# A change to a kernel

A Trainium2 kernel in raw Bass. Each change is traced through the code before it is run; then its result is given, and at the end why.

## The inputs

From the reference program:

~~~python
kernel_name = 'mk_decoder_postln_d1_seqx_r4_3c2bed'
~~~

The reference program's inputs, by name, type and shape:

~~~text
x: float32 [1, 2048, 256]
ctx_1024: float32 [1, 1601, 256]
L0_attn_W_in: float32 [256, 256]
L0_attn_b_in: float32 [256]
L0_attn_log_A: float32 [16, 16]
L0_attn_B_p: float32 [16, 16]
L0_attn_C_p: float32 [16, 16]
L0_attn_W_out: float32 [256, 256]
L0_attn_b_out: float32 [256]
L0_attn_gamma: float32 [256]
L0_attn_beta: float32 [256]
L0_xattn_Wq: float32 [256, 512]
L0_xattn_Wk: float32 [256, 512]
L0_xattn_Wv: float32 [256, 512]
L0_xattn_Wo: float32 [512, 256]
L0_xattn_bo: float32 [256]
L0_ffn_router_w: float32 [16, 256]
L0_ffn_gate_up_proj: float32 [16, 256, 512]
L0_ffn_down_proj: float32 [16, 256, 256]
L0_ffn_shared_gate_w: float32 [1024, 256]
L0_ffn_shared_up_w: float32 [1024, 256]
L0_ffn_shared_down_w: float32 [256, 1024]
~~~

## The kernel

This version passes the check below. Parts that the changes do not touch are left out, as marked.

~~~python
from contextlib import ExitStack
import concourse.bass as bass
from concourse import mybir
F32 = mybir.dt.float32
F32R = mybir.dt.float32r
I32 = mybir.dt.int32
ALU = mybir.AluOpType
ACT = mybir.ActivationFunctionType
AX = mybir.AxisListType
P = 128
S, D = 2048, 256
TILES = S // P
DK = D // P
# ... lines 14 to 21 left out
CHUNKS = S // QC
# ... lines 23 to 26 left out
def before_attention(nc, io, mem):
    K1, K2, V, ident = mem["K1"], mem["K2"], mem["V"], mem["ident"]
    with ExitStack() as ctx:
        def sb(name, shape, dt=F32):
            return ctx.enter_context(nc.sbuf_tensor(name, shape, dt))
        def sem(name):
            return ctx.enter_context(nc.semaphore(name))
        xT = sb("xT", [P, DK, S])
        z = xT[:, :, :].rearrange("p k (a n) -> p (k a) n", n=D)
        state = sb("state", [P, DK, S])
        xring = sb("xring", [P, 2, 4, D])
        w_in = sb("w_in", [P, DK, D])
        w_out = sb("w_out", [P, DK, D])
# ... lines 40 to 54 left out
        x1T, Q1, mxp, nm = mem["x1T"], mem["Q1"][0], mem["mxp"], mem["nm"]
# ... lines 56 to 106 left out
        def _(sp):
# ... lines 108 to 130 left out
            def store_x1b(g):
                sp.wait_ge(g_x1b, g + 1)
                sp.dma_start(io["x1b"].rearrange("(t p) n -> p t n", p=P)[:, 4 * g:4 * g + 4, :],
# ... lines 134 to 147 left out
        def _(pool):
# ... lines 149 to 158 left out
            def xb(g):
                pool.wait_ge(d_xring[g % 2], 16 * (g // 2 + 1))
                for t in range(4):
                    ins = pool.tensor_tensor(xring[:, g % 2, t], xring[:, g % 2, t], rows[:, 2, :], ALU.add)
                    ins.then_inc(g_xb, 1)
            def inverse(n, g, ready, done):
                pool.wait_ge(ready, 4 * (g + 1))
                link(pool.tensor_scalar(ve[:, n, 4 * g:4 * g + 4], mv[:, n, 4 * g:4 * g + 4, 1], EPS, None, ALU.add))
                pool.tensor_tensor(rstd[:, n, 4 * g:4 * g + 4], ve[:, n, 4 * g:4 * g + 4], mhalf[:], ALU.pow
                                   ).then_inc(done, 1)
            def x1b(g):
                pool.wait_ge(p_t, 4 * (g + 1))
                pool.wait_ge(a_x1, 4 * (g + 1))
                for t in range(4 * g, 4 * g + 4):
                    ins = pool.tensor_tensor(z[:, t, :], z[:, t, :], rows[:, 3, :], ALU.add)
                ins.then_inc(g_x1b, 1)
            def first(g):
                inverse(0, g, v_mv1, g_rstd1)
            def second(g):
                inverse(1, g, v_mv2, g_rstd2)
            for step, g in ((xb, 0), (xb, 1), (first, 0), (first, 1), (second, 0), (xb, 2), (first, 2), (second, 1),
                            (xb, 3), (first, 3), (x1b, 0), (second, 2), (x1b, 1), (second, 3), (x1b, 2), (x1b, 3)):
                step(g)
        @block.scalar
        def _(act):
# ... lines 184 to 202 left out
            def transposed(t):
                act.wait_ge(p_t, t + 1)
                if t < QT:
                    act.activation(x1T[:, :, t * P:(t + 1) * P], banks[t % 2][:, 0:D].rearrange("p (k n) -> p k n", k=DK),
# ... lines 207 to 210 left out
                act.activation(x1Tb[:, t % 2], banks[t % 2][:, 0:D].rearrange("p (k n) -> p k n", k=DK),
                               ACT.Copy).then_inc(a_t, 1)
                act.wait_ge(a_t, t + 1)
                act.dma_start(io["x1T"].rearrange("(k p) n -> p k n", p=P)[:, :, t * P:(t + 1) * P],
# ... lines 215 to 228 left out
        def _(dve):
# ... lines 230 to 236 left out
            dve.tensor_tensor(bB[:], cols[:, 0], cols[:, 2], ALU.mult).then_inc(prep, 1)
            dve.tensor_scalar(decay[:, 1], decay[:, 0], 1.0, None, ALU.add).then_inc(prep, 1)
# ... lines 239 to 241 left out
            for k in range(DK):
                dve.tensor_scalar(w_out[:, k], w_out[:, k], cols[:, 3, k:k + 1], None, ALU.mult).then_inc(prep, 1)
            dve.wait_ge(prep, 3)
            for n in range(8):
# ... lines 246 to 250 left out
                dve.tensor_tensor_scan(u, decay[:, 2, e:e + 1].to_broadcast([P, 512]), u,
                                       state[:, e, c * 512 - 1:c * 512] if c else 0.0,
                                       ALU.mult, ALU.add).then_inc(v_scan, 1)
# ... lines 254 to 260 left out
            def norm_a(t):
# ... lines 262 to 264 left out
                dve.tensor_tensor(z[:, t], banks[2 + t % 2][:, 0:D], rows[:, 0, :], ALU.add).then_inc(v_z, 1)
# ... lines 266 to 268 left out
            def norm_b(t):
# ... lines 270 to 272 left out
                link(dve.scalar_tensor_tensor(z[:, t], z[:, t], mv[:, 0, t, 0:1], rows[:, 1, :], ALU.subtract, ALU.mult))
                dve.scalar_tensor_tensor(z[:, t], z[:, t], rstd[:, 0, t:t + 1], xring[:, (t // 4) % 2, t % 4],
                                         ALU.mult, ALU.add).then_inc(v_b, 1)
# ... lines 276 to 278 left out
            def shifts(g):
                dve.wait_ge(g_rstd2, g + 1)
                tiles = slice(4 * g, 4 * g + 4)
                dve.scalar_tensor_tensor(shift[:, tiles], mv[:, 1, tiles, 0], -1.0, rstd[:, 1, tiles], ALU.mult, ALU.mult
# ... lines 283 to 298 left out
        def _(pe):
# ... lines 300 to 312 left out
            def out_proj(t):
# ... lines 314 to 316 left out
                for k in range(DK):
                    mm = pe.matmul(banks[2 + t % 2][:, 0:D], state[:, k, t * P:(t + 1) * P], w_out[:, k, :],
# ... lines 319 to 351 left out
            def query(_):
# ... lines 353 to 355 left out
                for k in range(DK):
                    mm = pe.matmul(banks[2][:], wq0[:, k, :], x1T[:, k, :], start=(k == 0), stop=(k == DK - 1))
# ... lines 358 to 379 left out
def attention(nc, io, mem):
    K1, K2, V, ident = mem["K1"], mem["K2"], mem["V"], mem["ident"]
    x1T, mxp, nm = mem["x1T"], mem["mxp"], mem["nm"]
    with ExitStack() as ctx:
        def sb(name, shape, dt=F32):
            return ctx.enter_context(nc.sbuf_tensor(name, shape, dt))
        def sem(name):
            return ctx.enter_context(nc.semaphore(name))
        wq = sb("wq", [P, DK, HID])
        wo = sb("wo", [P, PAIRS, D])
# ... lines 390 to 440 left out
        def _(sp):
            def queries(F, par, n):
                sp.wait_ge(a_hi, (F + 1) * 2)
                sp.sem_inc(s_free, 1)
                if n:
                    sp.wait_ge(p_qk, SEED + (F - 1) * KT)
                sp.sem_inc(s_free, 1)
                sp.dma_start(Q2[0:DH, par].bitcast(F32), Q1[par][0:DH].bitcast(F32)).then_inc(d_q2[par], 16)
            def maxima(F, par):
                sp.wait_ge(v_mT, F + 1)
                sp.sem_inc(s_free, 1)
# ... lines 452 to 454 left out
            def store(c):
                sp.wait_ge(v_x2, (c + 1) * QT)
                sp.sem_inc(s_free, 1)
                sp.dma_start(io["x2"].rearrange("(t p) n -> p t n", p=P)[:, bass.ds(c * QT, QT), :], x1[:]).then_inc(d_x2, 16)
                sp.sem_inc(s_free, 1)
            def chunk(c, first, last):
                for p in range(PAIRS):
                    F = c * PAIRS + (p + 1)
                    maxima(c * PAIRS + p, p % 2)
                    if not (last and p == PAIRS - 1):
                        queries(F, parity(p), True)
                    if p == PAIRS - 2 and not last:
                        sp.wait_ge(p_q, (c + 1) * PAIRS)
                        sp.sem_inc(s_free, 1)
                        sp.sem_inc(s_free, 1)
                        sp.dma_start(x1T[:], io["x1T"].rearrange("(k p) n -> p k n", p=P)[:, :, bass.ds((c + 1) * QC, QC)]
                                     ).then_inc(d_x1Tc, 16)
                    if p == 1 and not first:
                        store(c - 1)
                        sp.wait_ge(d_x2, c * 16)
                        sp.sem_inc(s_free, 1)
                        sp.dma_start(x1[:], io["x1b"].rearrange("(t p) n -> p t n", p=P)[:, bass.ds(c * QT, QT), :]
# ... lines 477 to 480 left out
            sp.dma_start(x1[:], io["x1b"].rearrange("(t p) n -> p t n", p=P)[:, 0:QT, :]).then_inc(d_x1c, 16)
            chunk(0, True, False)
            with sp.Fori(1, CHUNKS - 1) as c:
# ... lines 484 to 486 left out
        def _(pool):
            pool.sem_inc(g_add, G_ADDS)
# ... lines 489 to 494 left out
            def inverse(c):
                pool.wait_ge(v_mv3, (c + 1) * QT)
                pool.tensor_tensor(ve3[:], mv3[:, :, 1], eps3[:], ALU.add).then_inc(g_link3, 1)
                pool.wait_ge(g_link3, c + 1)
                pool.tensor_tensor(rstd3[:], ve3[:], mhalf3[:], ALU.pow).then_inc(g_rs3, 1)
                pool.wait_ge(g_rs3, c + 1)
            def chunk(c, first, last):
                for p in range(PAIRS):
                    shared = LAST_V if last and p == PAIRS - 1 else ()
                    for n, t in enumerate(t for t in range(2, KT) if t not in shared):
                        if p == 0 and t == KT - 1 and not first:
                            inverse(c - 1)
# ... lines 507 to 515 left out
                        pool.tensor_tensor(accG[0:r], so_far[0:r], probs[0:r, (p * KT + t) % RING], ALU.add).then_inc(g_add, 1)
            chunk(0, True, False)
            with pool.Fori(1, CHUNKS - 1) as c:
# ... lines 519 to 521 left out
        def _(act):
            act.sem_inc(a_probs, 2)
            act.sem_inc(a_av, SEED)
# ... lines 525 to 552 left out
            def chunk(c, first, last):
                for p in range(PAIRS):
                    ahead = not (last and p == PAIRS - 1)
# ... lines 556 to 565 left out
            act.sem_inc(a_hi, 2)
            chunk(0, True, False)
            with act.Fori(1, CHUNKS - 1) as c:
# ... lines 569 to 572 left out
        def _(dve):
            def q_low(F, par):
                for h in range(2):
                    dve.wait_ge(a_hi, F * 2 + (h + 1))
                    ins = dve.tensor_tensor(Q1[par][DH:P, h], mx[par][DH * h:DH * h + DH, :],
                                            Q1[par][0:DH, h].bitcast(F32), ALU.subtract).then_inc(v_lo, 1)
                dve.wait_ge(v_lo, F * 2 + 2)
                dve.sem_inc(v_mx, 1)
# ... lines 581 to 591 left out
            def max_row(F, par):
# ... lines 593 to 595 left out
                dve.sem_inc(v_misc, 1)
            def divide(c, p, i):
# ... lines 598 to 604 left out
                if i == QT - 1:
                    dve.sem_inc(v_misc, 1)
# ... lines 607 to 610 left out
                dve.tensor_tensor(oT[:, p, cols], o_raw[:, cols], rsum[:, cols], ALU.mult).then_inc(v_o, 1)
            def residual(c, i, bank):
# ... lines 613 to 615 left out
                dve.tensor_tensor(x1[:, i], bank[:, (i % 2) * D:(i % 2 + 1) * D], x1[:, i], ALU.add).then_inc(v_r, 1)
# ... lines 617 to 619 left out
                if i % 2:
                    dve.sem_inc(v_misc, 1)
                dve.bn_stats(st6[:, i], x1[:, i]).then_inc(v_link3, 1)
                dve.wait_ge(v_link3, c * QT + (i + 1))
                dve.sem_inc(v_stats, 1)
                dve.bn_aggr(mv3[:, i], st6[:, i]).then_inc(v_mv3, 1)
            def norm(c):
                dve.wait_ge(g_rs3, c + 1)
                for i in range(QT):
                    dve.tensor_scalar(x1[:, i], x1[:, i], mv3[:, i, 0:1], rstd3[:, i:i + 1], ALU.subtract, ALU.mult
                                      ).then_inc(v_x2, 1)
            def first_sum(c, p):
                dve.wait_ge(a_probs, (c * PAIRS + p) * KT + 4)
                dve.wait_ge(g_add, (c * PAIRS + p) * G_ADDS + 1)
                dve.tensor_tensor(accD[:], probs[:, (p * KT) % RING], probs[:, (p * KT + 1) % RING], ALU.add
                                  ).then_inc(v_add, 1)
            def chunk(c, first, last):
                for p in range(PAIRS):
                    ahead = not (last and p == PAIRS - 1)
                    F = c * PAIRS + (p + 1)
                    between = {1: lambda: first_sum(c, p)}
                    if p or not first:
                        before = (c, p - 1) if p else (c - 1, PAIRS - 1)
                        for i, n in enumerate(DIVIDE_AFTER):
                            between[n] = lambda i=i: divide(*before, i)
# ... lines 645 to 650 left out
                    if p == 0 and first:
                        dve.sem_inc(v_misc, 3)
# ... lines 653 to 655 left out
                    else:
                        for n in sorted(between):
                            between[n]()
                        for n, t in enumerate(LAST_V):
# ... lines 660 to 664 left out
                            else:
                                dve.wait_ge(v_add, CHUNKS * PAIRS + n)
                                dve.tensor_tensor(accL[0:r], accL[0:r], place, ALU.add).then_inc(v_add, 1)
            dve.sem_inc(v_o, SEED)
            dve.sem_inc(v_misc, SEED)
            dve.sem_inc(v_lo, 2)
            dve.sem_inc(v_mx, STEP_MX)
            dve.sem_inc(v_nm, 1)
            chunk(0, True, False)
            with dve.Fori(1, CHUNKS - 1) as c:
# ... lines 675 to 681 left out
        def _(pe):
            pe.sem_inc(p_pv, RING)
            for begun in (p_qk, p_sum, p_wo):
                pe.sem_inc(begun, SEED)
            pe.sem_inc(p_q, 1)
            pe.sem_inc(p_mx, STEP_MX - 1)
            def q_proj(pair, par):
                for k in range(DK):
                    mm = pe.matmul(mx[par][:], wq[:, k, pair * P:(pair + 1) * P], x1T[:, k, :],
# ... lines 691 to 730 left out
            def sums(c, p, use, shared=False):
# ... lines 732 to 740 left out
                for acc in parts:
                    for h in range(2):
                        mm = pe.matmul(misc[h * DH:(h + 1) * DH, :], ones[:], acc[:, h * QC:(h + 1) * QC],
                                       start=acc is parts[0], stop=acc is parts[-1])
                mm.then_inc(p_sum, 1)
            def output(c, a):
# ... lines 747 to 749 left out
                for i in (2 * a, 2 * a + 1):
                    for p in range(PAIRS):
                        mm = pe.matmul(misc[:, (i % 2) * D:(i % 2 + 1) * D], oT[:, p, i * P:(i + 1) * P], wo[:, p, :],
                                       start=(p == 0), stop=(p == PAIRS - 1))
                    mm.then_inc(p_wo, 1)
            def last_output(end):
# ... lines 756 to 759 left out
                for i in range(QT):
                    if end:
                        pe.wait_ge(v_o, SEED + (steps - 1) * QT + (i + 1))
                    for p in ((PAIRS - 1,) if end else range(PAIRS - 1)):
                        mm = pe.matmul(mx[i // 2][:, (i % 2) * D:(i % 2 + 1) * D], oT[:, p, i * P:(i + 1) * P], wo[:, p, :],
# ... lines 765 to 767 left out
            def chunk(c, first, last):
                for p in range(PAIRS):
                    ahead = not (last and p == PAIRS - 1)
                    F, pair, par = c * PAIRS + (p + 1), (p + 1) % PAIRS, parity(p)
                    before = (c, p - 1) if p else None if first else (c - 1, PAIRS - 1)
# ... lines 773 to 788 left out
                    if before:
                        values(*before, KT - 1)
                    scores_2(c, p, 0)
                    scores_2(c, p, 1)
                    if before:
                        sums(*before, sum_use(*before))
# ... lines 795 to 806 left out
            with pe.Fori(1, CHUNKS - 1) as c:
                chunk(c, False, False)
            chunk(CHUNKS - 1, False, True)
            values(CHUNKS - 1, PAIRS - 1, KT - 1)
            last_output(False)
            sums(CHUNKS - 1, PAIRS - 1, LAST_SUM_USE, shared=True)
            last_output(True)
EXPERTS, FE = 16, 256
# ... lines 815 to 821 stand in the diff
    with ExitStack() as ctx:
        def sb(name, shape, dt=F32):
# ... lines 824 to 830 stand in the diff
        wu = sb("wu", [P, DK, SF])
# ... lines 832 to 839 stand in the diff
        top = sb("top", [P, TILES])
        esc = sb("esc", [P, 3, TILES])
        work = sb("work", [P, 2, TILES, EXPERTS])
        oneh = sb("oneh", [P, TILES, EXPERTS])
        rev = sb("rev", [P, TILES])
        carry = sb("carry", [P, TILES + 1, EXPERTS])
        nt = sb("nt", [P, EXPERTS])
# ... lines 847 to 854 stand in the diff
        rsl = sb("rsl", [P, 2, QT])
        constl = sb("constl", [P, 2, QT])
        bt = [ctx.enter_context(nc.psum_tensor(f"bt{i}", [P, 512], F32)) for i in range(2)]
        bg = [ctx.enter_context(nc.psum_tensor(f"bg{i}", [P, 512], F32)) for i in range(2)]
        bu = [ctx.enter_context(nc.psum_tensor(f"bu{i}", [P, 512], F32)) for i in range(2)]
        br = ctx.enter_context(nc.psum_tensor("br", [P, 512], F32))
        bp = ctx.enter_context(nc.psum_tensor("bp", [P, 512], F32))
        d_x2i = [sem(f"d_x2i{c}") for c in range(CHUNKS - 1)]
        v_st, v_mvl, g_vel, g_rsl, v_last = sem("v_st"), sem("v_mvl"), sem("g_vel"), sem("g_rsl"), sem("v_last")
        d_gu = [sem(f"d_gu{i}") for i in range(2)]
        d_r, d_wd, d_zero, d_scatter = sem("d_r"), sem("d_wd"), sem("d_zero"), sem("d_scatter")
        g_zero = sem("g_zero")
        p_tr, a_tr, p_lg = sem("p_tr"), sem("a_tr"), sem("p_lg")
# ... lines 868 to 873 stand in the diff
        def _(sp):
            def load_x2(c):
                sp.dma_start(x2[:, c * QT:(c + 1) * QT], io["x2"].rearrange("(t p) n -> p t n", p=P)[:, c * QT:(c + 1) * QT, :]
                             ).then_inc(d_x2i[c], 16)
            load_x2(0)
            for i in range(2):
                half = slice(i * SF // 2, (i + 1) * SF // 2)
                sp.dma_start(wg[:, :, half], io["s_gateT"].rearrange("(k p) n -> p k n", p=P)[:, :, half]).then_inc(d_gu[i], 16)
                sp.dma_start(wu[:, :, half], io["s_upT"].rearrange("(k p) n -> p k n", p=P)[:, :, half]).then_inc(d_gu[i], 16)
                if i == 0:
                    load_x2(1)
                    sp.dma_start(wr[:], io["routerT"].rearrange("(k p) n -> p k n", p=P)).then_inc(d_r, 16)
                    load_x2(2)
            sp.dma_start(grid[:], io["grid"]).then_inc(d_r, 16)
# ... lines 888 to 895 stand in the diff
                             ).then_inc(mem["d_experts"], 16)
# ... lines 897 to 903 stand in the diff
            pool.memset(constl[:, 0], EPS).then_inc(g_vel, 1)
            pool.wait_ge(g_vel, 1)
            pool.memset(constl[:, 1], -0.5).then_inc(g_vel, 1)
            pool.wait_ge(g_vel, 2)
            pool.wait_ge(v_mvl, QT)
            pool.tensor_tensor(rsl[:, 0], mvl[:, :, 1], constl[:, 0], ALU.add).then_inc(g_vel, 1)
            pool.wait_ge(g_vel, 3)
            pool.tensor_tensor(rsl[:, 1], rsl[:, 0], constl[:, 1], ALU.pow).then_inc(g_rsl, 1)
            pool.memset(zero[:], 0.0).then_inc(g_zero, 1)
            pool.wait_ge(g_zero, 1)
            pool.memset(allone[:], 1.0).then_inc(g_zero, 1)
            pool.wait_ge(g_zero, 2)
            pool.memset(onesr[:], 1.0).then_inc(g_zero, 1)
            pool.wait_ge(g_zero, 3)
            pool.memset(carry[:, 0, :], 0.0).then_inc(g_zero, 1)
            pool.wait_ge(g_zero, 4)
# ... lines 920 to 928 stand in the diff
                                        x2s[:, t, :], None).then_inc(d_scatter, 16)
        @block.scalar
        def _(act):
            def copy_transposed(c):
                for t in range(c * QT, (c + 1) * QT):
                    act.wait_ge(p_tr, t + 1)
                    act.activation(x2T[:, :, t * P:(t + 1) * P], bt[t % 2][:, 0:D].rearrange("p (k n) -> p k n", k=DK),
                                   ACT.Copy).then_inc(a_tr, 1)
            def gates(c):
                for f in range(FK):
# ... lines 939 to 944 left out
                    if isinstance(c, int) and f == CHUNKS - 1:
                        act.wait_ge(v_route, 2)
                        act.activation(esc[:, 0], top[:], ACT.Exp, scale=-1.0).then_inc(a_sc, 1)
            copy_transposed(0)
            gates(0)
            with act.Fori(1, CHUNKS) as c:
                gates(c)
        @block.vector
        def _(dve):
            n_route = [0]
            def step(ins):
                n_route[0] += 1
                ins.then_inc(v_route, 1)
                dve.wait_ge(v_route, n_route[0])
            def by_tile(ap):
                return ap.unsqueeze(2).to_broadcast([P, TILES, EXPERTS])
            def by_expert(ap, n=TILES):
                return ap.unsqueeze(1).to_broadcast([P, n, EXPERTS])
# ... lines 963 to 968 stand in the diff
                step(dve.tensor_tensor(work[:, 1], work[:, 0], by_expert(grid[:, GRID_REV:GRID_REV + EXPERTS]), ALU.mult))
                step(dve.tensor_reduce(rev[:], work[:, 1], AX.X, ALU.max))
                dve.tensor_tensor(oneh[:], by_expert(grid[:, GRID_REV:GRID_REV + EXPERTS]), by_tile(rev[:]), ALU.is_equal
                                  ).then_inc(v_oh, 1)
                dve.wait_ge(a_sc, 1)
                dve.tensor_scalar(esc[:, 1], esc[:, 0], 1.0, None, ALU.add).then_inc(v_score, 1)
                dve.wait_ge(v_score, 1)
                dve.reciprocal(esc[:, 2], esc[:, 1]).then_inc(v_score, 1)
            def count():
                dve.wait_ge(p_px, 1)
                dve.wait_ge(g_zero, 4)
                for t in range(TILES):
                    step(dve.tensor_tensor(carry[:, t + 1], bp[:, 256 + t * EXPERTS:256 + (t + 1) * EXPERTS], carry[:, t],
                                           ALU.add))
            def place():
                counts = carry[:, TILES, :].unsqueeze(2).to_broadcast([P, EXPERTS, TILES])
                thresholds = grid[:, GRID_THR:GRID_THR + TILES].unsqueeze(1).to_broadcast([P, EXPERTS, TILES])
                step(dve.tensor_tensor(work[:, 0], counts, thresholds, ALU.is_gt))
                step(dve.tensor_reduce(nt[:], work[:, 0], AX.X, ALU.add))
                step(dve.tensor_tensor_scan(incl[:], onesr[:], nt[:], 0.0, ALU.mult, ALU.add))
                step(dve.tensor_tensor(off[:, 0], incl[:], nt[:], ALU.subtract))
                step(dve.tensor_scalar(off[:, 1], off[:, 0], float(P), None, ALU.mult))
                step(dve.tensor_tensor(work[:, 0], bp[:, 0:256].rearrange("p (t n) -> p t n", n=EXPERTS),
                                       carry[:, 0:TILES, :], ALU.add))
                step(dve.tensor_tensor(work[:, 1], work[:, 0], by_expert(off[:, 1]), ALU.add))
                step(dve.tensor_tensor(work[:, 0], work[:, 1], oneh[:], ALU.mult))
# ... lines 995 to 1002 stand in the diff
            def hidden(c, f):
                dve.wait_ge(a_silu, c * FK + (f + 1))
                dve.tensor_tensor(hT[:, f], silu[:, f % 2], bu[f % 2][:], ALU.mult).then_inc(v_h, 1)
            def residual(c):
                for i in range(QT):
                    dve.wait_ge(p_dn, c * QT + (i + 1))
                    t = c * QT + i
                    xx = x2[:, t] if isinstance(t, int) else x2[:, bass.ds(t, 1), :].squeeze(1)
                    dve.tensor_tensor(xx, bt[i % 2][:, 0:D], xx, ALU.add).then_inc(v_base, 1)
# ... lines 1012 to 1017 left out
            for i in range(QT):
                dve.tensor_scalar(x2[:, TILES - QT + i], mem["x1"][:, i], mvl[:, i, 0:1], rsl[:, 1, i:i + 1],
                                  ALU.subtract, ALU.mult).then_inc(v_last, 1)
# ... lines 1021 to 1026 left out
            dve.wait_ge(g_x2s, TILES)
            residual(0)
            with dve.Fori(1, CHUNKS) as c:
# ... lines 1030 to 1033 left out
        def _(pe):
            def logits(t):
                pe.wait_ge(a_tr, t + 1)
                for k in range(DK):
                    mm = pe.matmul(br[:, t * EXPERTS:(t + 1) * EXPERTS], x2T[:, k, t * P:(t + 1) * P], wr[:, k, :],
# ... lines 1039 to 1041 left out
            def transposes(c):
# ... lines 1043 to 1046 left out
                for t in range(c * QT, (c + 1) * QT):
                    if t >= 2:
                        pe.wait_ge(a_tr, t - 1)
                    for k in range(DK):
                        mm = pe.transpose(bt[t % 2][:, k * P:(k + 1) * P], x2[:, t, k * P:(k + 1) * P], ident[:])
                    mm.then_inc(p_tr, 1)
            def gate_up(c, f):
                cols = slice(c * 512, (c + 1) * 512) if isinstance(c, int) else bass.ds(c * 512, 512)
# ... lines 1055 to 1061 left out
            def down(c):
                pe.wait_ge(v_h, (c + 1) * FK)
                for i in range(QT):
                    if i >= 2 or not isinstance(c, int):
                        pe.wait_ge(v_base, c * QT + max(i - 1, 0))
                    for f in range(FK):
                        mm = pe.matmul(bt[i % 2][:, 0:D], hT[:, f, i * P:(i + 1) * P], wd[:, f, :],
                                       start=(f == 0), stop=(f == FK - 1))
                    mm.then_inc(p_dn, 1)
# ... lines 1071 to 1086 left out
                    pe.matmul(bp[:, 0:256], upper[:], oneh[:].rearrange("p t n -> p (t n)"), start=True, stop=True)
                    pe.matmul(bp[:, 256:512], allone[:], oneh[:].rearrange("p t n -> p (t n)"), start=True, stop=True
                              ).then_inc(p_px, 1)
            pe.wait_ge(d_wd, 16)
            down(0)
            with pe.Fori(1, CHUNKS) as c:
                for f in range(FK):
# ... lines 1094 to 1099 stand in the diff
    with ExitStack() as ctx:
        def sb(name, shape, dt=F32):
# ... lines 1102 to 1113 stand in the diff
        ve4 = sb("ve4", [P, TILES])
        rstd4 = sb("rstd4", [P, TILES])
        shift4 = sb("shift4", [P, TILES])
        mhalf4 = sb("mhalf4", [P, 4])
        eps4 = sb("eps4", [P, 4])
        bx = [ctx.enter_context(nc.psum_tensor(f"bx{i}", [P, 512], F32)) for i in range(2)]
        bgu = [ctx.enter_context(nc.psum_tensor(f"bgu{i}", [P, 512], F32)) for i in range(2)]
        bh = [ctx.enter_context(nc.psum_tensor(f"bh{i}", [P, 512], F32)) for i in range(2)]
        by = [ctx.enter_context(nc.psum_tensor(f"by{i}", [P, 512], F32)) for i in range(2)]
        d_xs = [sem(f"d_xs{i}") for i in range(UNROLL)]
        d_y = [sem(f"d_y{i}") for i in range(UNROLL)]
# ... lines 1125 to 1131 stand in the diff
        v_st4, a_out = sem("v_st4"), sem("a_out")
        block = ctx.enter_context(nc.Block())
        @block.sync
        def _(sp):
            xs_rows = io["sorted_x"].rearrange("(t p) n -> p t n", p=P)
            def load(j, r):
# ... lines 1138 to 1150 stand in the diff
                sp.dma_start(out_rows[:, 4 * g:4 * g + 4, :], base[:, 4 * g:4 * g + 4, :]).then_inc(d_out, 16)
            sp.wait_ge(d_out, 16 * TILES // 4)
        @block.gpsimd
        def _(pool):
            pool.memset(mhalf4[:], -0.5).then_inc(g_c4, 1)
# ... lines 1156 to 1186 stand in the diff
            def copy_x(j, r):
                act.wait_ge(p_x, j + 1)
                act.activation(xsT[:, r], bx[r % 2][:, 0:D], ACT.Copy).then_inc(a_x, 1)
            def gate(j, r):
                act.wait_ge(p_e, j + 1)
                act.activation(sil[:, r], bgu[r % 2][:, 0:FE], ACT.Silu).then_inc(a_s, 1)
# ... lines 1193 to 1203 stand in the diff
            for t in range(TILES):
                if t % 4 == 0:
                    act.wait_ge(v_shift, t // 4 + 1)
                act.activation(base[:, t], base[:, t], ACT.Identity, bias=shift4[:, t:t + 1], scale=rstd4[:, t:t + 1]
                               ).then_inc(a_out, 1)
        @block.vector
        def _(dve):
            def product(j, r):
                dve.wait_ge(a_s, j + 1)
                dve.tensor_tensor(h[:, r], sil[:, r], bgu[r % 2][:, FE:2 * FE], ALU.mult).then_inc(v_hh, 1)
            def copy_h(j, r):
                dve.wait_ge(p_h, j + 1)
                dve.tensor_copy(hTt[:, r], bh[r % 2][:, 0:FE]).then_inc(v_hT, 1)
            def copy_y(j, r, stored):
# ... lines 1218 to 1241 stand in the diff
                    dve.bn_stats(st7[:, t - 1], base[:, t - 1]).then_inc(v_st4, 1)
                if 2 <= t <= TILES + 1:
                    dve.wait_ge(v_st4, t - 1)
                    dve.bn_aggr(mv4[:, t - 2], st7[:, t - 2]).then_inc(v_mv4, 1)
                if t >= 9 and t % 4 == 1:
                    g = (t - 9) // 4
                    dve.wait_ge(g_r4, g + 1)
                    dve.scalar_tensor_tensor(shift4[:, 4 * g:4 * g + 4], mv4[:, 4 * g:4 * g + 4, 0], -1.0,
                                             rstd4[:, 4 * g:4 * g + 4], ALU.mult, ALU.mult).then_inc(v_shift, 1)
        @block.tensor
        def _(pe):
            def expert_of(j):
                return pe.value_load(te[0:1, bass.ds(j, 1)], min_val=0, max_val=EXPERTS - 1)
            def transpose_x(j, r, landed):
# ... lines 1256 to 1258 left out
                for k in range(DK):
                    mm = pe.transpose(bx[r % 2][:, k * P:(k + 1) * P], xs[:, r, k * P:(k + 1) * P], ident[:])
                mm.then_inc(p_x, 1)
            def gate_up(j, r, e):
                pe.wait_ge(a_x, j + 1)
                for k in range(DK):
                    mm = pe.matmul(bgu[r % 2][:], xsT[:, r, k * P:(k + 1) * P],
                                   w_gate_up[:, bass.ds(e * DK + k, 1), :].squeeze(1), start=(k == 0), stop=(k == DK - 1))
                mm.then_inc(p_e, 1)
            def transpose_h(j, r):
                pe.wait_ge(v_hh, j + 1)
                if not (isinstance(j, int) and j < 2):
                    pe.wait_ge(v_hT, j - 1)
                for k in range(DK):
                    mm = pe.transpose(bh[r % 2][:, k * P:(k + 1) * P], h[:, r, k * P:(k + 1) * P], ident[:])
                mm.then_inc(p_h, 1)
            def down(j, r):
                e = expert_of(j)
                pe.wait_ge(v_hT, j + 1)
                if not (isinstance(j, int) and j < 2):
                    pe.wait_ge(v_y, j - 1)
                for k in range(DK):
                    mm = pe.matmul(by[r % 2][:, 0:D], hTt[:, r, k * P:(k + 1) * P],
                                   w_down[:, bass.ds(e * DK + k, 1), :].squeeze(1), start=(k == 0), stop=(k == DK - 1))
                mm.then_inc(p_y, 1)
            def slot(j, n, i):
                r0, r1, r2 = n, (n + 1) % UNROLL, (n + 2) % UNROLL
                e = expert_of(j)
                if not (isinstance(j, int) and j == ETILES - 1):
                    transpose_x(j + 1, r2, (i + 1 + (n + 2) // UNROLL) * 16)
                transpose_h(j - 1, r0)
                gate_up(j, r1, e)
                down(j - 1, r0)
            transpose_x(0, 0, 16)
            transpose_x(1, 1, 16)
            pe.wait_ge(mem["d_experts"], 16 * 2 * EXPERTS // 4)
# ... lines 1295 to 1308 stand in the diff
        x1 = outer.enter_context(nc.sbuf_tensor("x1", [P, QT, D], F32))
        with ExitStack() as ctx:
            mem = {"ident": ident, "x1": x1}
            for name, shape, dt in (("K1", [P, HEADS, KEYS_PAD], F32R), ("K2", [P, HEADS, KEYS_PAD], F32R),
                                    ("V", [P, KT, HID], F32),
                                    ("x1T", [P, DK, QC], F32),
                                    ("mxp", [P, 2, TILE_U, len(KC)], F32),
                                    ("nm", [P, 2, TILE_U], F32)):
                mem[name] = ctx.enter_context(nc.sbuf_tensor(name, shape, dt))
            mem["Q1"] = [ctx.enter_context(nc.sbuf_tensor("Q1a", [P, 2, QC], F32R))]
            before_attention(nc, io, mem)
            if stages > 1:
                attention(nc, io, mem)
        if stages > 2:
            mem = {"ident": ident, "x1": x1, "d_experts": outer.enter_context(nc.semaphore("d_experts"))}
            for name, shape, dt in (("x2", [P, TILES, D], F32),
# ... lines 1325 to 1335 stand in the diff
           L0_ffn_shared_up_w, L0_ffn_shared_down_w):
    import numpy as np
    import concourse.bacc as bacc
    from concourse.bass_utils import run_bass_kernel_spmd
    ctx_rows = ctx_1024[0]
    host = {
        "x": x[0], "xT": x[0].T, "ctxT": np.concatenate([ctx_rows, ctx_rows[-1:]]).T,
        "w_inT": L0_attn_W_in.T, "w_outT": L0_attn_W_out.T,
        "cols": np.stack([np.reshape(a, (DK, P)) for a in (L0_attn_b_in, L0_attn_log_A, L0_attn_B_p, L0_attn_C_p)]
                         ).transpose(2, 0, 1),
        "b_out": L0_attn_b_out, "gamma": L0_attn_gamma, "beta": L0_attn_beta, "bo": L0_xattn_bo,
        "wq": L0_xattn_Wq, "wk": L0_xattn_Wk, "wv": L0_xattn_Wv, "wo": L0_xattn_Wo,
# ... lines 1348 to 1355 stand in the diff
    for name, a in host.items():
        a = np.ascontiguousarray(a)
        arrays["in_" + name] = a
        io[name] = nc.dram_tensor("in_" + name, a.shape, mybir.dt.from_np(a.dtype), kind="ExternalInput").ap()
    for name, shape in _SCRATCH.items():
        io[name] = nc.dram_tensor("scratch_" + name, shape, F32, kind="Internal").ap()
    io["out"] = nc.dram_tensor("out_0", (S, D), F32, kind="ExternalOutput").ap()
    program(nc, io)
    r = run_bass_kernel_spmd(nc, [arrays], core_ids=[0])
    return r.results[0]["out_0"].reshape(1, S, D)
~~~

## The check

Each version is built for the chip and then run in the instruction-level simulator with its race detector on. The run must end, and the outputs must be finite and agree with the reference within bounds. A version can fail by a data race, a semaphore race, a deadlock, NaN or inf, wrong values, a read of memory that it has not written, or a refusal by the build. The simulator fills memory that was never written with NaN and refuses most reads of bytes that still belong to an earlier tile. The race detector takes semaphore waits and drains, with what follows from them, as order. Queue order serves between TensorE's matmuls and transposes, except in the row-tile case below; on another engine it does not order a compute instruction's write after an earlier compute instruction's read, whatever the distance. It also counts as data races, when nothing orders them, two engines on one PSUM bank and 32-partition quadrant, reads included; two matmuls from different row tiles of one tiling mode into one bank and quadrant; and two Pool instructions in which different Q7 cores both read or both write the same 16 partitions, the cores being counted from each operand's start partition. A wait on an engine's compute instruction covers its earlier compute instructions. Most reads of SBUF or PSUM bytes last written under another tensor's name are refused, padding included.

## Change 1, to the kernel above

~~~diff
--- before.py
+++ after.py
@@ -815,7 +815,10 @@
 SF = 1024
 FK = SF // P
 ETILES = TILES + EXPERTS - 1
-GRID_REV, GRID_THR, GRID_J = 0, EXPERTS, EXPERTS + TILES
+GRID_REV, GRID_THR, GRID_J, GRID_ID = 0, EXPERTS, EXPERTS + TILES, EXPERTS + TILES + ETILES
+GRID = GRID_ID + TILES
+ROW = D + 1
+ZT = 4
 def route_and_share(nc, io, mem):
     x2, pos, te, ident = mem["x2"], mem["pos"], mem["te"], mem["ident"]
     w_gate_up, w_down = mem["w_gate_up"], mem["w_down"]
@@ -824,7 +827,7 @@
             return ctx.enter_context(nc.sbuf_tensor(name, shape, dt))
         def sem(name):
             return ctx.enter_context(nc.semaphore(name))
-        x2s = sb("x2s", [P, TILES, D])
+        x2s = sb("x2s", [P, TILES, ROW])
         x2T = sb("x2T", [P, DK, S])
         wr = sb("wr", [P, DK, EXPERTS])
         wg = sb("wg", [P, DK, SF])
@@ -832,8 +835,8 @@
         wd = sb("wd", [P, FK, D])
         upper = sb("upper", [P, P])
         allone = sb("allone", [P, P])
-        grid = sb("grid", [P, EXPERTS + TILES + 2 * TILES])
-        zero = sb("zero", [P, 4, D])
+        grid = sb("grid", [P, GRID])
+        zero = sb("zero", [P, ZT, ROW])
         silu = sb("silu", [P, 2, 512])
         hT = sb("hT", [P, FK, 512])
         lg = sb("lg", [P, TILES, EXPERTS])
@@ -847,8 +850,8 @@
         incl = sb("incl", [P, EXPERTS])
         off = sb("off", [P, 2, EXPERTS])
         posf = sb("posf", [P, TILES])
-        cmpj = sb("cmpj", [P, 2 * TILES, EXPERTS])
-        tef = sb("tef", [P, 2, 2 * TILES])
+        cmpj = sb("cmpj", [P, ETILES, EXPERTS])
+        tef = sb("tef", [P, 2, ETILES])
         onesr = sb("onesr", [P, EXPERTS])
         stl = sb("stl", [P, QT, 6])
         mvl = sb("mvl", [P, QT, 2])
@@ -868,6 +871,7 @@
         v_route = sem("v_route")
         a_sc, v_oh, p_px, v_pos, v_score, g_x2s = (sem("a_sc"), sem("v_oh"), sem("p_px"), sem("v_pos"),
                                                    sem("v_score"), sem("g_x2s"))
+        v_ids = sem("v_ids")
         p_gu, a_silu, v_h, p_dn, v_base = sem("p_gu"), sem("a_silu"), sem("v_h"), sem("p_dn"), sem("v_base")
         block = ctx.enter_context(nc.Block())
         @block.sync
@@ -888,8 +892,10 @@
             sp.dma_start(upper[:], io["upper"]).then_inc(d_r, 16)
             sp.dma_start(wd[:], io["s_downT"].rearrange("(k p) n -> p k n", p=P)).then_inc(d_wd, 16)
             sp.wait_ge(g_zero, 1)
-            for t in range(0, 2 * TILES, 4):
-                sp.dma_start(io["sorted_x"].rearrange("(t p) n -> p t n", p=P)[:, t:t + 4, :], zero[:]).then_inc(d_zero, 16)
+            for t in range(0, ETILES, ZT):
+                n = min(ZT, ETILES - t)
+                sp.dma_start(io["sorted_x"].rearrange("(t p) n -> p t n", p=P)[:, t:t + n, :], zero[:, 0:n]
+                             ).then_inc(d_zero, 16)
             for e in range(0, EXPERTS, 4):
                 sp.dma_start(w_gate_up[:, e * DK:(e + 4) * DK, :],
                              io["gate_up"].rearrange("e (k p) n -> p (e k) n", p=P)[:, e * DK:(e + 4) * DK, :]
@@ -897,7 +903,7 @@
                 sp.dma_start(w_down[:, e * DK:(e + 4) * DK, :],
                              io["down"].rearrange("e (k p) n -> p (e k) n", p=P)[:, e * DK:(e + 4) * DK, :]
                              ).then_inc(mem["d_experts"], 16)
-            sp.wait_ge(d_zero, 16 * 2 * TILES // 4)
+            sp.wait_ge(d_zero, 16 * ((ETILES + ZT - 1) // ZT))
             sp.wait_ge(d_scatter, 16 * TILES)
         @block.gpsimd
         def _(pool):
@@ -920,9 +926,10 @@
             pool.wait_ge(v_score, 2)
             pool.wait_ge(v_last, QT)
             for t in range(TILES):
-                pool.tensor_scalar(x2s[:, t], x2[:, t], esc[:, 2, t:t + 1], 0.0, ALU.mult, ALU.add).then_inc(g_x2s, 1)
+                pool.tensor_scalar(x2s[:, t, 0:D], x2[:, t], esc[:, 2, t:t + 1], 0.0, ALU.mult, ALU.add).then_inc(g_x2s, 1)
             pool.wait_ge(v_pos, 1)
-            pool.wait_ge(d_zero, 16 * 2 * TILES // 4)
+            pool.wait_ge(v_ids, 1)
+            pool.wait_ge(d_zero, 16 * ((ETILES + ZT - 1) // ZT))
             for t in range(TILES):
                 pool.wait_ge(g_x2s, t + 1)
                 pool.indirect_dma_start(io["sorted_x"][:, :], bass.IndirectOffsetOnAxis(pos[:, t:t + 1], 0),
@@ -963,6 +970,7 @@
             def choose():
                 dve.wait_ge(p_lg, 1)
                 dve.wait_ge(d_r, 48)
+                dve.tensor_copy(x2s[:, :, D], grid[:, GRID_ID:GRID_ID + TILES]).then_inc(v_ids, 1)
                 step(dve.tensor_copy(lg[:], br[:, 0:TILES * EXPERTS].rearrange("p (t n) -> p t n", n=EXPERTS)))
                 step(dve.tensor_reduce(top[:], lg[:], AX.X, ALU.max))
                 step(dve.tensor_tensor(work[:, 0], lg[:], by_tile(top[:]), ALU.is_equal))
@@ -995,8 +1003,8 @@
                 step(dve.tensor_reduce(posf[:], work[:, 0], AX.X, ALU.add))
                 dve.tensor_copy(pos[:], posf[:]).then_inc(v_pos, 1)
             def experts():
-                tiles = grid[:, GRID_J:GRID_J + 2 * TILES].unsqueeze(2).to_broadcast([P, 2 * TILES, EXPERTS])
-                step(dve.tensor_tensor(cmpj[:], by_expert(incl[:], 2 * TILES), tiles, ALU.is_le))
+                tiles = grid[:, GRID_J:GRID_J + ETILES].unsqueeze(2).to_broadcast([P, ETILES, EXPERTS])
+                step(dve.tensor_tensor(cmpj[:], by_expert(incl[:], ETILES), tiles, ALU.is_le))
                 step(dve.tensor_reduce(tef[:, 0], cmpj[:], AX.X, ALU.add))
                 step(dve.tensor_scalar(tef[:, 1], tef[:, 0], float(EXPERTS - 1), None, ALU.min))
                 step(dve.tensor_copy(te[:], tef[:, 1]))
@@ -1094,6 +1102,7 @@
                     gate_up(c, f)
                 down(c)
 UNROLL = 6
+TURNS = (ETILES - 1) // UNROLL
 def experts(nc, io, mem):
     base, pos, te, ident = mem["x2"], mem["pos"], mem["te"], mem["ident"]
     w_gate_up, w_down = mem["w_gate_up"], mem["w_down"]
@@ -1102,12 +1111,13 @@
             return ctx.enter_context(nc.sbuf_tensor(name, shape, dt))
         def sem(name):
             return ctx.enter_context(nc.semaphore(name))
-        xs = sb("xs", [P, UNROLL, D])
+        xs = sb("xs", [P, UNROLL, ROW])
         xsT = sb("xsT", [P, UNROLL, D])
         sil = sb("sil", [P, UNROLL, FE])
         h = sb("h", [P, UNROLL, FE])
         hTt = sb("hTt", [P, UNROLL, FE])
         ysb = sb("ysb", [P, UNROLL, D])
+        row = sb("row", [P, UNROLL], mybir.dt.uint32)
         yg = sb("yg", [P, TILES, D])
         st7 = sb("st7", [P, TILES, 6])
         mv4 = sb("mv4", [P, TILES, 2])
@@ -1125,7 +1135,7 @@
         d_yg = [sem(f"d_yg{i}") for i in range(4)]
         d_out = sem("d_out")
         g_c4 = sem("g_c4")
-        s_turn = sem("s_turn")
+        s_turn, v_row = sem("s_turn"), sem("v_row")
         p_x, a_x, p_e, a_s, v_hh, p_h, v_hT, p_y, v_y = (sem("p_x"), sem("a_x"), sem("p_e"), sem("a_s"), sem("v_hh"),
                                                          sem("p_h"), sem("v_hT"), sem("p_y"), sem("v_y"))
         v_f, v_mv4, g_l4, g_r4, v_shift = sem("v_f"), sem("v_mv4"), sem("g_l4"), sem("g_r4"), sem("v_shift")
@@ -1138,13 +1148,22 @@
                 sp.dma_start(xs[:, r], xs_rows[:, bass.ds(j, 1), :].squeeze(1)).then_inc(d_xs[r], 16)
             for r in range(UNROLL):
                 load(r, r)
-            with sp.Fori(0, (ETILES - 1) // UNROLL - 1) as i:
+            with sp.Fori(0, TURNS - 1) as i:
                 for r in range(UNROLL):
                     sp.wait_ge(p_x, i * UNROLL + (r + 1))
+                    sp.wait_ge(v_row, i * UNROLL + (r + 1))
                     sp.sem_inc(s_turn, 1)
                     load(i * UNROLL + (r + UNROLL), r)
-            sp.wait_ge(p_x, ETILES - UNROLL)
-            load(ETILES - 1, 0)
+            for j in range(TURNS * UNROLL, ETILES):
+                sp.wait_ge(p_x, j - UNROLL + 1)
+                sp.wait_ge(v_row, j - UNROLL + 1)
+                load(j, j % UNROLL)
+            for r in range(UNROLL):
+                sp.wait_ge(d_y[r], 16 * ((ETILES - 1 - r) // UNROLL + 1))
+            for g in range(TILES // 4):
+                sp.dma_start(yg[:, 4 * g:4 * g + 4, :],
+                             io["routed"][1:S + 1, :].rearrange("(t p) n -> p t n", p=P)[:, 4 * g:4 * g + 4, :]
+                             ).then_inc(d_yg[g], 16)
             out_rows = io["out"].rearrange("(t p) n -> p t n", p=P)
             for g in range(TILES // 4):
                 sp.wait_ge(a_out, 4 * (g + 1))
@@ -1156,31 +1175,22 @@
             pool.wait_ge(g_c4, 1)
             pool.memset(eps4[:], EPS).then_inc(g_c4, 1)
             pool.wait_ge(g_c4, 2)
-            y_rows = io["sorted_y"].rearrange("(t p) n -> p t n", p=P)
             def store(j, r):
                 pool.wait_ge(v_y, j + 1)
                 pool.sem_inc(g_c4, 1)
-                pool.dma_start(y_rows[:, bass.ds(j, 1), :].squeeze(1), ysb[:, r]).then_inc(d_y[r], 16)
-            with pool.Fori(0, (ETILES - 1) // UNROLL) as i:
+                pool.indirect_dma_start(io["routed"][:, :], bass.IndirectOffsetOnAxis(row[:, r:r + 1], 0),
+                                        ysb[:, r, :], None).then_inc(d_y[r], 16)
+            with pool.Fori(0, TURNS) as i:
                 for r in range(UNROLL):
                     store(i * UNROLL + r, r)
-            store(ETILES - 1, 0)
-            for r in range(UNROLL):
-                pool.wait_ge(d_y[r], 16 * ((ETILES - 1 - r) // UNROLL + 1))
-            def gather(g):
-                for t in range(4 * g, 4 * g + 4):
-                    pool.indirect_dma_start(yg[:, t, :], None, io["sorted_y"][:, :],
-                                            bass.IndirectOffsetOnAxis(pos[:, t:t + 1], 0)).then_inc(d_yg[g], 16)
+            for j in range(TURNS * UNROLL, ETILES):
+                store(j, j % UNROLL)
             def inverse(g):
                 pool.wait_ge(v_mv4, 4 * (g + 1))
                 pool.tensor_tensor(ve4[:, 4 * g:4 * g + 4], mv4[:, 4 * g:4 * g + 4, 1], eps4[:], ALU.add).then_inc(g_l4, 1)
                 pool.wait_ge(g_l4, g + 1)
                 pool.tensor_tensor(rstd4[:, 4 * g:4 * g + 4], ve4[:, 4 * g:4 * g + 4], mhalf4[:], ALU.pow).then_inc(g_r4, 1)
-            for g in range(3):
-                gather(g)
-            inverse(0)
-            gather(3)
-            for g in range(1, 4):
+            for g in range(4):
                 inverse(g)
         @block.scalar
         def _(act):
@@ -1193,11 +1203,11 @@
             copy_x(0, 0)
             copy_x(1, 1)
             gate(0, 0)
-            with act.Fori(0, (ETILES - 1) // UNROLL - 1) as i:
+            with act.Fori(0, TURNS) as i:
                 for n in range(UNROLL):
                     copy_x(i * UNROLL + (n + 2), (2 + n) % UNROLL)
                     gate(i * UNROLL + (n + 1), (1 + n) % UNROLL)
-            for j in range(ETILES - UNROLL, ETILES):
+            for j in range(TURNS * UNROLL + 1, ETILES):
                 if j + 1 < ETILES:
                     copy_x(j + 1, (j + 1) % UNROLL)
                 gate(j, j % UNROLL)
@@ -1218,24 +1228,29 @@
                 dve.wait_ge(p_y, j + 1)
                 if stored is not None:
                     dve.wait_ge(d_y[r], stored)
+                dve.tensor_copy(row[:, r:r + 1], xs[:, r, D:D + 1]).then_inc(v_row, 1)
+                dve.wait_ge(v_row, j + 1)
                 dve.tensor_copy(ysb[:, r], by[r % 2][:, 0:D]).then_inc(v_y, 1)
             product(0, 0)
             for j in range(1, 1 + UNROLL):
                 copy_h(j - 1, (j - 1) % UNROLL)
                 product(j, j % UNROLL)
                 copy_y(j - 1, (j - 1) % UNROLL, None)
-            with dve.Fori(1, (ETILES - 1) // UNROLL) as i:
+            with dve.Fori(1, TURNS) as i:
                 for n in range(UNROLL):
                     j = i * UNROLL + (1 + n)
                     copy_h(j - 1, n)
                     product(j, (1 + n) % UNROLL)
                     copy_y(j - 1, n, i * 16)
-            copy_h(ETILES - 1, 0)
-            copy_y(ETILES - 1, 0, 16 * ((ETILES - 1) // UNROLL))
+            for j in range(TURNS * UNROLL + 1, ETILES + 1):
+                copy_h(j - 1, (j - 1) % UNROLL)
+                if j < ETILES:
+                    product(j, j % UNROLL)
+                copy_y(j - 1, (j - 1) % UNROLL, 16 * ((j - 1) // UNROLL))
             for t in range(TILES + 6):
                 if t < TILES:
                     if t % 4 == 0:
-                        dve.wait_ge(d_yg[t // 4], 64)
+                        dve.wait_ge(d_yg[t // 4], 16)
                     dve.tensor_tensor(base[:, t], base[:, t], yg[:, t], ALU.add).then_inc(v_f, 1)
                 if 1 <= t <= TILES:
                     dve.wait_ge(v_f, t)
@@ -1295,14 +1310,13 @@
             gate_up(0, 0, expert_of(0))
             for n in range(UNROLL):
                 slot(1 + n, n, 0)
-            with pe.Fori(1, (ETILES - 1) // UNROLL - 1) as i:
+            with pe.Fori(1, TURNS) as i:
                 for n in range(UNROLL):
                     slot(i * UNROLL + (1 + n), n, i)
-            last = (ETILES - 1) // UNROLL - 1
-            for n in range(UNROLL):
-                slot(last * UNROLL + 1 + n, n, last)
-            transpose_h(ETILES - 1, 0)
-            down(ETILES - 1, 0)
+            for j in range(TURNS * UNROLL + 1, ETILES):
+                slot(j, (j - 1) % UNROLL, (j - 1) // UNROLL)
+            transpose_h(ETILES - 1, (ETILES - 1) % UNROLL)
+            down(ETILES - 1, (ETILES - 1) % UNROLL)
 def program(nc, io, stages=3):
     with ExitStack() as outer:
         ident = outer.enter_context(nc.sbuf_tensor("ident", [P, P], F32))
@@ -1325,11 +1339,11 @@
                                     ("w_gate_up", [P, EXPERTS * DK, 2 * FE], F32),
                                     ("w_down", [P, EXPERTS * DK, D], F32),
                                     ("pos", [P, TILES], mybir.dt.uint32),
-                                    ("te", [P, 2 * TILES], I32)):
+                                    ("te", [P, ETILES], I32)):
                 mem[name] = outer.enter_context(nc.sbuf_tensor(name, shape, dt))
             route_and_share(nc, io, mem)
             experts(nc, io, mem)
-_SCRATCH = {"x1b": (S, D), "x1T": (D, S), "x2": (S, D), "sorted_x": (2 * S, D), "sorted_y": (ETILES * P, D)}
+_SCRATCH = {"x1b": (S, D), "x1T": (D, S), "x2": (S, D), "sorted_x": (ETILES * P, ROW), "routed": (S + 1, D)}
 def kernel(x, ctx_1024, L0_attn_W_in, L0_attn_b_in, L0_attn_log_A, L0_attn_B_p, L0_attn_C_p, L0_attn_W_out,
            L0_attn_b_out, L0_attn_gamma, L0_attn_beta, L0_xattn_Wq, L0_xattn_Wk, L0_xattn_Wv, L0_xattn_Wo,
            L0_xattn_bo, L0_ffn_router_w, L0_ffn_gate_up_proj, L0_ffn_down_proj, L0_ffn_shared_gate_w,
@@ -1348,8 +1362,9 @@
         "routerT": L0_ffn_router_w.T, "gate_up": L0_ffn_gate_up_proj, "down": L0_ffn_down_proj,
         "s_gateT": L0_ffn_shared_gate_w.T, "s_upT": L0_ffn_shared_up_w.T, "s_downT": L0_ffn_shared_down_w.T,
         "ident": np.eye(P, dtype=np.float32), "upper": np.triu(np.ones((P, P), np.float32), 1),
-        "grid": np.tile(np.concatenate([EXPERTS - np.arange(EXPERTS), P * np.arange(TILES), np.arange(2 * TILES)]
+        "grid": np.concatenate([np.tile(np.concatenate([EXPERTS - np.arange(EXPERTS), P * np.arange(TILES), np.arange(ETILES)]
                                        ).astype(np.float32), (P, 1)),
+                                (1 + np.arange(P)[:, None] + P * np.arange(TILES)[None, :]).astype(np.float32)], 1),
     }
     nc = bacc.Bacc("TRN2", target_bir_lowering=False, num_devices=1)
     io, arrays = {}, {}
~~~

### Trace

1. The diff in order.
 - Constants: `GRID_ID`, `GRID`, `ROW = D + 1`, `ZT = 4`.
 - Routing buffers: `x2s`, `zero` are widened to ROW; `grid` is resized to GRID; `cmpj`, `tef` are resized to ETILES; semaphore `v_ids` is new.
 - SP zero fill of `sorted_x`: ETILES tiles in pieces of ZT, with new `d_zero` targets.
 - Pool: scaled rows go to `x2s[:, t, 0:D]`; the scatter also waits on `v_ids`.
 - DVE: an id column is copied into `x2s[:, :, D]`; `experts()` uses ETILES.
 - Experts stage: `TURNS`, wider `xs`, new `row` (uint32), `v_row`.
 - SP: loads also wait on `v_row`; new remainder loop; waits on all `d_y`, then four plain loads of `yg` from `routed`.
 - Pool: stores become scatters through `row`; the gathers are removed.
 - ACT, DVE, PE: loop bounds are rewritten in `TURNS`.
 - `te`, scratch shapes and the host `grid` are changed.

2. Constants. S = 2048 and P = 128 give TILES = 16. EXPERTS = 16, so ETILES = 31. GRID_ID = 16 + 16 + 31 = 63 and GRID = 79. The host grid has 16 + 16 + 31 tiled columns plus 16 id columns, 79 in all. The shapes agree. D = 256, ROW = 257.

3. Zero fill. `range(0, 31, 4)` gives t = 0, 4, ..., 28: eight DMAs, the last with n = 3, covering tiles 28 to 30. The target is 16 * ((31 + 3) // 4) = 128, which eight increments of 16 reach. Does the memset still cover the source? `pool.memset(zero[:], 0.0)` covers the whole widened tile, and SP waits `g_zero` 1. The padding rows of `sorted_x` therefore hold id 0.

4. Who writes `x2s` column 256 before the scatter? `dve.tensor_copy(x2s[:, :, D], grid[:, GRID_ID:GRID_ID + TILES])` follows `dve.wait_ge(d_r, 48)`, the full count of the three printed `d_r` DMAs. Pool waits `v_ids` 1 before the scatters. Pool's own writes touch columns 0 to 255, which are disjoint bytes. All 257 columns are written under that name.

5. Is `row` safe? In `copy_y(j, r)` DVE waits `p_y` j + 1 and, from the second use, `d_y[r]`, before `dve.tensor_copy(row[:, r:r + 1], xs[:, r, D:D + 1])`. The old scatter that read `row[:, r]` has then landed. Pool waits `v_y` j + 1, whose instruction follows `dve.wait_ge(v_row, j + 1)`. The reader `xs[:, r, D]` is released to the next load by `sp.wait_ge(v_row, i * UNROLL + (r + 1))`: load 6 needs v_row 1, load 29 needs 24. PE reaches `down(0)` in slot 1 while tile 6 is needed first in slot 5, so the extra wait makes no cycle. The copy converts float ids up to 2048, exact in fp32.

6. Scatter targets. Ids 1 to 2048 go to distinct rows of `routed`, which has 2049 rows; all padding rows go to row 0. The Trainium skill's DMA page says indices repeated in one scatter leave one writer's data. Row 0 is never read, since SP loads `io["routed"][1:S + 1, :]`. Several scatters in flight may both write row 0 with no wait between them: a real but unread write-write overlap. The code alone does not show whether the detector resolves indirect rows, so this stays a possible race.

7. `yg` loads. Slot 0 expects 16 * ((30 - 0) // 6 + 1) = 96, slot 1 expects 16 * (29 // 6 + 1) = 80. Scatters j = 0, 6, ..., 30 give six on slot 0, and j = 1, 7, ..., 25 give five on slot 1. The target of DVE becomes 16 per group, matching one DMA per `d_yg[g]`. The removed gathers took the pool waits on `d_y` with them, and SP now holds them.

8. TURNS = (31 - 1) // 6 = 5. The end of `Fori` is exclusive: the previous ACT code ran `Fori(0, 4)` with gates 1 to 24 and continued with j = 25.
 SP now: `Fori(0, 4)` loads tiles 6 to 29, then `range(30, 31)` loads tile 30 into slot 0 after `p_x` 25. Loads end at tile 30.
 Pool: `Fori(0, 5)` stores 0 to 29, then 30.
 DVE: `Fori(1, 5)` covers products 7 to 30, then `range(31, 32)` runs `copy_h(30, 0)`, no product, `copy_y(30, 0, 80)`. These bounds agree with 31 tiles.

9. ACT: `with act.Fori(0, TURNS) as i`, so i = 0 to 4. At i = 0 it runs copy_x 2 to 7 and gates 1 to 6. At i = 2: copies 14 to 19, gates 13 to 18. At i = 4, n = 0: `copy_x(26, 2)`, `gate(25, 1)`. At i = 4, n = 5: `copy_x(31, 1)`, then `gate(30, 0)`. Does tile 31 exist? `copy_x` issues `act.wait_ge(p_x, j + 1)`, so it waits p_x 32. The guard `if j + 1 < ETILES` sits only in the tail, and `range(31, 31)` is empty. The last turn, previously unrolled with that guard, is now inside the hardware loop without it.

10. Could PE supply the 32nd p_x? `with pe.Fori(1, TURNS) as i` gives i = 1 to 4, slots 7 to 30. Slot 30 is i = 4, n = 5. In it j is a loop value, so `if not (isinstance(j, int) and j == ETILES - 1)` is true and `transpose_x(31, 1, ...)` is emitted. Its landed argument is (4 + 1 + (5 + 2) // 6) * 16 = 96 for slot 1. By step 8, slot 1 is loaded with tiles 1, 7, 13, 19, 25: d_xs[1] ends at 80. The opening lines of `transpose_x` are left out, but the argument named `landed` has no use in its printed lines, so its wait belongs there: 96 against 80.

11. The consequence. PE stops at slot 30 before `transpose_h(29)`, `gate_up(30)` and `down(29)`. ACT stops at p_x 32 with only 31 transposes done. DVE's product 30 needs a_s 31, which needs `gate(30)`, behind ACT's blocked copy. For comparison, tile 30 itself (n = 4, slot 0) asks 96 and gets 96, so only the nonexistent tile 31 is short. SP's wait for the last `d_y` never ends either, so no output is written.

12. Weighing. The stall on tile 31 is fixed by counts and occurs on every schedule. The overlap on row 0 of `routed` from step 6 is only a possible report, though it would come earlier in the run. Routing, zero fill and the `row` handshake close. The forecast is a hang in the experts stage.

Verdict before the run: it deadlocks (chance of passing: 4 in 100).

### Result

The version failed with a data race.

~~~text
RaceCondition: Single-core race (core 0)
WRITE(scratch_routed) without proper synchronization with prior op WRITE(scratch_routed) that updates d_y1 to 16, but this WRITE only waited on d_y1 >= 0. Both are SDMA packets (numbered per (queue, engine) ring, over the whole run, in the order their producers registered them): prior is packets on SWDGE queue 0 (qPoolDynamic) engines 8,9,10,11,12,13,14,15 (#17 on engine 0); current is packets on SWDGE queue 0 (qPoolDynamic) engines 0,1,2,3,4,5,6,7,8,9,10,11,12,13,14,15 (#18 on engine 0): the two DMAs spray these bytes over their engines differently (or the simulator does not know which engine [cut]
Prior Instruction I-8056 :  PL DMACopy out=[dt.float32@scratch_routed_set:[[256, 2049], [1, 256]]] in=[dt.float32@ysb_set+256:[[1536, 128], [1, 256]], dt.uint32@row_set+1:[[6, 128], [1, 1]], R[Pool_last_index_8054]] queue=qPoolDynamic mode=Copy oob_is_err=True cce_op=AluOpType.bypass single_packet=False ant_dge_precooked=False  update:S[d_y1]+=16
Current Instruction I-8063 :  PL DMACopy out=[dt.float32@scratch_routed_set:[[256, 2049], [1, 256]]] in=[dt.float32@ysb_set+512:[[1536, 128], [1, 256]], dt.uint32@row_set+2:[[6, 128], [1, 1]], R[Pool_last_index_8061]] queue=qPoolDynamic mode=Copy oob_is_err=True cce_op=AluOpType.bypass single_packet=False ant_dge_precooked=False  update:S[d_y2]+=16
~~~

## Trying a fix

Step 6 found it: the prior write, counted by `d_y1`, is scatter 1; the current one, counted by `d_y2`, is scatter 2; both can write padding row 0. The engine explanation is cut. Each scatter must land before the next. Steps 9 to 11's tile 31 stall is mended too.

~~~diff
--- before.py
+++ after.py
@@ -1176,14 +1176,15 @@
             pool.memset(eps4[:], EPS).then_inc(g_c4, 1)
             pool.wait_ge(g_c4, 2)
-            def store(j, r):
+            def store(j, r, landed):
                 pool.wait_ge(v_y, j + 1)
                 pool.sem_inc(g_c4, 1)
                 pool.indirect_dma_start(io["routed"][:, :], bass.IndirectOffsetOnAxis(row[:, r:r + 1], 0),
                                         ysb[:, r, :], None).then_inc(d_y[r], 16)
+                pool.wait_ge(d_y[r], landed)
             with pool.Fori(0, TURNS) as i:
                 for r in range(UNROLL):
-                    store(i * UNROLL + r, r)
+                    store(i * UNROLL + r, r, (i + 1) * 16)
             for j in range(TURNS * UNROLL, ETILES):
-                store(j, j % UNROLL)
+                store(j, j % UNROLL, 16 * (j // UNROLL + 1))
             def inverse(g):
                 pool.wait_ge(v_mv4, 4 * (g + 1))
@@ -1204,9 +1205,9 @@
             copy_x(1, 1)
             gate(0, 0)
-            with act.Fori(0, TURNS) as i:
+            with act.Fori(0, TURNS - 1) as i:
                 for n in range(UNROLL):
                     copy_x(i * UNROLL + (n + 2), (2 + n) % UNROLL)
                     gate(i * UNROLL + (n + 1), (1 + n) % UNROLL)
-            for j in range(TURNS * UNROLL + 1, ETILES):
+            for j in range((TURNS - 1) * UNROLL + 1, ETILES):
                 if j + 1 < ETILES:
                     copy_x(j + 1, (j + 1) % UNROLL)
@@ -1311,8 +1312,8 @@
             for n in range(UNROLL):
                 slot(1 + n, n, 0)
-            with pe.Fori(1, TURNS) as i:
+            with pe.Fori(1, TURNS - 1) as i:
                 for n in range(UNROLL):
                     slot(i * UNROLL + (1 + n), n, i)
-            for j in range(TURNS * UNROLL + 1, ETILES):
+            for j in range((TURNS - 1) * UNROLL + 1, ETILES):
                 slot(j, (j - 1) % UNROLL, (j - 1) // UNROLL)
             transpose_h(ETILES - 1, (ETILES - 1) % UNROLL)
~~~

Pool waits for each scatter's full count, 16 to 80 on slots 1 to 5 and 96 at tile 30, before issuing the next, so writes to row 0 are ordered. ACT and PE unroll tiles 25 to 30; their integer guards drop tile 31. Pool's new waits depend only on issued DMAs, so they add no cycle. The remaining risk is repeated row 0 inside one scatter, or a later fault not yet reached. Chance of passing: 84 in 100.

The patched version passed the check.

The run confirms that the patched version passes, but not which hunk did what: the loop-bound hunks were never run alone, and it was not run on a chip. The waits cure the race with real order, giving up all overlap between scatters. Scatter 30's added wait orders no later scatter. The forecast's "16 to 80 on slots 1 to 5" omits slot 0, which also waits 16 to 80 before its 96 at tile 30.

## Why change 1 failed

The DMA page of the Trainium skill gives the deciding rule: sharing an engine or queue does not order a DMA's write after an earlier DMA's write; waiting for the first one's full completion count does. Before the change, the stores went to disjoint tiles of `sorted_y`, so they needed no such wait.

On a chip this race would harm no output: real ids 1 to 2048 are distinct, and SP reads only `[1:S + 1, :]`, after all `d_y` waits. Only the checker objects to the race.

The trace in hindsight. Step 6 found the overlap but left it "a possible race", and step 12 ranked the hang above it. The assumption was that the report depended on how indirect rows are resolved. It does not. Unresolved, all scatters overlap. Resolved, 31 * 128 = 3968 writes minus 2048 tokens leave 1920 on row 0, so at least 15 of 31 scatters touch it. The only `d_y` wait before a store is DVE's on the same slot, six scatters back; at most six scatters can be pairwise six or more apart. An unordered pair is therefore certain from the printed lines. It also comes before the hang: scatters 0 to 28 are issued by then, at least 13 of them touch row 0, and at most five of them can be pairwise six or more apart.

Steps 8 to 11 hold in their numbers. The hang also rests on PE's wait for `landed` in `transpose_x`, whose lines are left out. The hang itself was never seen in a run: the race came first, and the patched version, which ends the hardware loops of ACT and PE at `TURNS - 1`, no longer has it.

To carry over. When plain stores to disjoint tiles become indirect scatters with a shared dump row, count how many scatters must hit that row and check that completion waits, directly or through a chain, order each such pair, even if the row is never read. Rank a certain early race above a certain later hang.
